# Layer 1 pipeline: output transposes alternate between two PSUM banks, and the per-step slot tables are rescheduled to match

A Trainium2 kernel in raw Bass, reviewed for correctness before it was run.

## The reference

~~~python
import numpy as np
import jax
import jax.numpy as jnp
def _softmax(x, axis=-1):
    return jax.nn.softmax(x, axis=axis)
def _gelu(x):
    return jax.nn.gelu(x, approximate=True)
def _silu(x):
    return jax.nn.silu(x)
def _sigmoid(x):
    return jax.nn.sigmoid(x)
def _layernorm(x, axis=-1, eps=1e-05):
    m = jnp.mean(x, axis=axis, keepdims=True)
    v = jnp.var(x, axis=axis, keepdims=True)
    return (x - m) / jnp.sqrt(v + eps)
def _scatter_add(tgt, idx, src, axis=0):
    return tgt.at[idx].add(src)
def _segment_sum(src, seg, n):
    return jax.ops.segment_sum(src, seg, n)
kernel_name = 'mk_adaln_d2_jaxref_r8_f45a03'
def setup_inputs(seed: int=0):
    np.random.seed(seed)
    _w = jnp.asarray
    def _L0_attn_setup():
        import jax, jax.numpy as jnp
        import numpy as np
        BH = 32
        BW = 32
        key = jax.random.key(seed)
        k1, k2, k3, k4 = jax.random.split(key, 4)
        B, S, K, N = (2, 256, 512, 512)
        data = jax.random.normal(k1, (B, S, K), dtype=jnp.float32)
        weight = jax.random.normal(k2, (N, K), dtype=jnp.float32) * 0.02
        bias = jax.random.normal(k3, (N,), dtype=jnp.float32) * 0.02
        Nb, Kb = (N // BH, K // BW)
        block_on = jax.random.uniform(k4, (Nb, Kb)) < 0.3
        mask = jnp.repeat(jnp.repeat(block_on, BH, axis=0), BW, axis=1).astype(jnp.int32)
        return {'data': data, 'mask': mask, 'weight': weight, 'bias': bias}
    _L0_attn_in = _L0_attn_setup()
    def _L0_ffn_setup():
        import jax, jax.numpy as jnp
        import numpy as np
        D_MODEL = 512
        D_HIDDEN = 1376
        RANK = 16
        BATCH, SEQ = (2, 256)
        def _matmul_lora(x, w, a, b, scale=1.0):
            out = jnp.einsum('bsd,hd->bsh', x, w)
            out = out + jnp.einsum('bsr,hr->bsh', jnp.einsum('bsd,rd->bsr', x, a), b) * scale
            return out
        key = jax.random.key(seed)
        ks = jax.random.split(key, 10)
        s = 0.02
        return {'x': jax.random.normal(ks[0], (BATCH, SEQ, D_MODEL), jnp.float32), 'gate_w': jax.random.normal(ks[1], (D_HIDDEN, D_MODEL), jnp.float32) * s, 'up_w': jax.random.normal(ks[2], (D_HIDDEN, D_MODEL), jnp.float32) * s, 'down_w': jax.random.normal(ks[3], (D_MODEL, D_HIDDEN), jnp.float32) * s, 'gate_a': jax.random.normal(ks[4], (RANK, D_MODEL), jnp.float32) * s, 'gate_b': jax.random.normal(ks[5], (D_HIDDEN, RANK), jnp.float32) * s, 'up_a': jax.random.normal(ks[6], (RANK, D_MODEL), jnp.float32) * s, 'up_b': jax.random.normal(ks[7], (D_HIDDEN, RANK), jnp.float32) * s, 'down_a': jax.random.normal(ks[8], (RANK, D_HIDDEN), jnp.float32) * s, 'down_b': jax.random.normal(ks[9], (D_MODEL, RANK), jnp.float32) * s}
    _L0_ffn_in = _L0_ffn_setup()
    _L0_c = _w((lambda *s: np.random.randn(*s).astype(np.float32) * 0.05)(1, 512))
    _L0_wmod = _w((lambda *s: np.random.randn(*s).astype(np.float32) * 0.05)(512, 6 * 512) * 512 ** (-0.5))
    def _L1_attn_setup():
        import jax, jax.numpy as jnp
        import numpy as np
        H = 512
        D_IN = 1024
        N = 16
        K = 4
        R = 32
        EPS = 1e-06
        def rms_forward(x, eps=EPS):
            xf = x.astype(jnp.float32)
            var = jnp.mean(xf * xf, axis=-1, keepdims=True)
            return (xf * jax.lax.rsqrt(var + eps)).astype(x.dtype)
        key = jax.random.key(seed)
        ks = jax.random.split(key, 10)
        s = 0.02
        hidden_states = jax.random.normal(ks[0], (2, 128, H), dtype=jnp.float32)
        W_in = jax.random.normal(ks[1], (2 * D_IN, H), dtype=jnp.float32) * s
        conv_w = jax.random.normal(ks[2], (D_IN, K), dtype=jnp.float32) * 0.2
        conv_b = jax.random.normal(ks[3], (D_IN,), dtype=jnp.float32) * 0.02
        W_x = jax.random.normal(ks[4], (R + 2 * N, D_IN), dtype=jnp.float32) * s
        W_dt = jax.random.normal(ks[5], (D_IN, R), dtype=jnp.float32) * s
        b_dt = jax.random.normal(ks[6], (D_IN,), dtype=jnp.float32) * 0.02
        A_log = jnp.log(jnp.broadcast_to(jnp.arange(1, N + 1, dtype=jnp.float32)[None, :], (D_IN, N)))
        D = jnp.ones((D_IN,), dtype=jnp.float32)
        W_out = jax.random.normal(ks[7], (H, D_IN), dtype=jnp.float32) * s
        return {'hidden_states': hidden_states, 'W_in': W_in, 'conv_w': conv_w, 'conv_b': conv_b, 'W_x': W_x, 'W_dt': W_dt, 'b_dt': b_dt, 'A_log': A_log, 'D': D, 'W_out': W_out}
    _L1_attn_in = _L1_attn_setup()
    def _L1_ffn_setup():
        import jax, jax.numpy as jnp
        import numpy as np
        R = 16
        ALPHA = 32
        SCALING = ALPHA / R
        E = 8
        TOP_K = 2
        key = jax.random.key(seed)
        ks = jax.random.split(key, 5)
        B, S, D = (4, 256, 512)
        x = jax.random.normal(ks[0], (B, S, D), dtype=jnp.float32)
        base_W = jax.random.normal(ks[1], (D, D), dtype=jnp.float32) * 0.02
        router_W = jax.random.normal(ks[2], (E, D), dtype=jnp.float32) * 0.02
        lora_A = jax.random.normal(ks[3], (E, D, R), dtype=jnp.float32) * 0.02
        lora_B = jax.random.normal(ks[4], (E, R, D), dtype=jnp.float32) * 0.02
        return {'x': x, 'base_W': base_W, 'router_W': router_W, 'lora_A': lora_A, 'lora_B': lora_B}
    _L1_ffn_in = _L1_ffn_setup()
    _L1_c = _w((lambda *s: np.random.randn(*s).astype(np.float32) * 0.05)(1, 512))
    _L1_wmod = _w((lambda *s: np.random.randn(*s).astype(np.float32) * 0.05)(512, 6 * 512) * 512 ** (-0.5))
    _d = {'L0_attn_data': _L0_attn_in['data'], 'L0_attn_mask': _L0_attn_in['mask'], 'L0_attn_weight': _L0_attn_in['weight'], 'L0_attn_bias': _L0_attn_in['bias'], 'L0_ffn_gate_w': _L0_ffn_in['gate_w'], 'L0_ffn_up_w': _L0_ffn_in['up_w'], 'L0_ffn_down_w': _L0_ffn_in['down_w'], 'L0_ffn_gate_a': _L0_ffn_in['gate_a'], 'L0_ffn_gate_b': _L0_ffn_in['gate_b'], 'L0_ffn_up_a': _L0_ffn_in['up_a'], 'L0_ffn_up_b': _L0_ffn_in['up_b'], 'L0_ffn_down_a': _L0_ffn_in['down_a'], 'L0_ffn_down_b': _L0_ffn_in['down_b'], 'L0_c': _L0_c, 'L0_wmod': _L0_wmod, 'L1_attn_W_in': _L1_attn_in['W_in'], 'L1_attn_conv_w': _L1_attn_in['conv_w'], 'L1_attn_conv_b': _L1_attn_in['conv_b'], 'L1_attn_W_x': _L1_attn_in['W_x'], 'L1_attn_W_dt': _L1_attn_in['W_dt'], 'L1_attn_b_dt': _L1_attn_in['b_dt'], 'L1_attn_A_log': _L1_attn_in['A_log'], 'L1_attn_D': _L1_attn_in['D'], 'L1_attn_W_out': _L1_attn_in['W_out'], 'L1_ffn_base_W': _L1_ffn_in['base_W'], 'L1_ffn_router_W': _L1_ffn_in['router_W'], 'L1_ffn_lora_A': _L1_ffn_in['lora_A'], 'L1_ffn_lora_B': _L1_ffn_in['lora_B'], 'L1_c': _L1_c, 'L1_wmod': _L1_wmod}
    _x0 = _d['L0_attn_data']
    _d['L0_attn_data'] = jax.random.normal(jax.random.fold_in(jax.random.key(seed), 1), (1, 2048, 512), dtype=_x0.dtype)
    del _x0
    return _d
def reference(L0_attn_data, L0_attn_mask, L0_attn_weight, L0_attn_bias, L0_ffn_gate_w, L0_ffn_up_w, L0_ffn_down_w, L0_ffn_gate_a, L0_ffn_gate_b, L0_ffn_up_a, L0_ffn_up_b, L0_ffn_down_a, L0_ffn_down_b, L0_c, L0_wmod, L1_attn_W_in, L1_attn_conv_w, L1_attn_conv_b, L1_attn_W_x, L1_attn_W_dt, L1_attn_b_dt, L1_attn_A_log, L1_attn_D, L1_attn_W_out, L1_ffn_base_W, L1_ffn_router_W, L1_ffn_lora_A, L1_ffn_lora_B, L1_c, L1_wmod):
    def _L0_attn_ref(data, mask, weight, bias):
        import jax, jax.numpy as jnp
        import numpy as np
        BH = 32
        BW = 32
        N, K = weight.shape
        Nb, Kb = (N // BH, K // BW)
        bm = mask.reshape(Nb, BH, Kb, BW).sum(axis=(1, 3)) > 0
        wb = weight.reshape(Nb, BH, Kb, BW) * bm[:, None, :, None].astype(weight.dtype)
        w = wb.reshape(N, K)
        out = jnp.einsum('bsk,nk->bsn', data, w) + bias
        return out
    def _L0_ffn_ref(x, gate_w, up_w, down_w, gate_a, gate_b, up_a, up_b, down_a, down_b):
        import jax, jax.numpy as jnp
        import numpy as np
        D_MODEL = 512
        D_HIDDEN = 1376
        RANK = 16
        BATCH, SEQ = (2, 256)
        def _matmul_lora(x, w, a, b, scale=1.0):
            out = jnp.einsum('bsd,hd->bsh', x, w)
            out = out + jnp.einsum('bsr,hr->bsh', jnp.einsum('bsd,rd->bsr', x, a), b) * scale
            return out
        gate = _matmul_lora(x, gate_w, gate_a, gate_b)
        up = _matmul_lora(x, up_w, up_a, up_b)
        hidden = jax.nn.silu(gate) * up
        out = _matmul_lora(hidden, down_w, down_a, down_b)
        return out
    def _L1_attn_ref(hidden_states, W_in, conv_w, conv_b, W_x, W_dt, b_dt, A_log, D, W_out):
        import jax, jax.numpy as jnp
        import numpy as np
        H = 512
        D_IN = 1024
        N = 16
        K = 4
        R = 32
        EPS = 1e-06
        def rms_forward(x, eps=EPS):
            xf = x.astype(jnp.float32)
            var = jnp.mean(xf * xf, axis=-1, keepdims=True)
            return (xf * jax.lax.rsqrt(var + eps)).astype(x.dtype)
        b, L, _ = hidden_states.shape
        proj = hidden_states @ W_in.T
        x, gate = (proj[..., :D_IN], proj[..., D_IN:])
        xpad = jnp.pad(x, ((0, 0), (K - 1, 0), (0, 0)))
        xc = conv_b
        for j in range(K):
            xc = xc + conv_w[:, j] * xpad[:, j:j + L, :]
        x = jax.nn.silu(xc)
        ssm = x @ W_x.T
        ts, Bm, Cm = (ssm[..., :R], ssm[..., R:R + N], ssm[..., R + N:])
        ts = rms_forward(ts)
        Bm = rms_forward(Bm)
        Cm = rms_forward(Cm)
        dt = jax.nn.softplus(ts @ W_dt.T + b_dt)
        A = -jnp.exp(A_log.astype(jnp.float32))
        def step(state, inp):
            dt_t, B_t, C_t, u_t = inp
            dA = jnp.exp(dt_t[..., None] * A)
            state = state * dA + (dt_t * u_t)[..., None] * B_t[:, None, :]
            y = jnp.einsum('bdn,bn->bd', state, C_t)
            return (state, y)
        init = jnp.zeros((b, D_IN, N), dtype=jnp.float32)
        xs = (dt.transpose(1, 0, 2), Bm.transpose(1, 0, 2), Cm.transpose(1, 0, 2), x.transpose(1, 0, 2))
        _, ys = jax.lax.scan(step, init, xs)
        y = ys.transpose(1, 0, 2) + x * D
        y = y * jax.nn.silu(gate)
        return y @ W_out.T
    def _L1_ffn_ref(x, base_W, router_W, lora_A, lora_B):
        import jax, jax.numpy as jnp
        import numpy as np
        R = 16
        ALPHA = 32
        SCALING = ALPHA / R
        E = 8
        TOP_K = 2
        base = jnp.einsum('bsd,od->bso', x, base_W)
        logits = jnp.einsum('bsd,ed->bse', x, router_W)
        probs = jax.nn.softmax(logits.astype(jnp.float32), axis=-1)
        top_vals, top_idx = jax.lax.top_k(probs, TOP_K)
        rw = top_vals / jnp.sum(top_vals, axis=-1, keepdims=True)
        w_dense = jnp.sum(jax.nn.one_hot(top_idx, E, dtype=rw.dtype) * rw[..., None], axis=-2).astype(x.dtype)
        mid = jnp.einsum('bsd,edr->bser', x, lora_A)
        mid = mid * w_dense[..., None]
        inc = jnp.einsum('bser,erd->bsd', mid, lora_B)
        return base + inc * SCALING
    x = L0_attn_data
    mod = (_silu(L0_c) @ L0_wmod).reshape(L0_c.shape[0], 6, 1, -1)
    sa, ca, ga, sb, cb, gb = (mod[:, 0], mod[:, 1], mod[:, 2], mod[:, 3], mod[:, 4], mod[:, 5])
    ga = (2 * (ga >= 0) - 1) * jnp.maximum(jnp.abs(ga), 0.25)
    gb = (2 * (gb >= 0) - 1) * jnp.maximum(jnp.abs(gb), 0.25)
    h = _layernorm(x, axis=-1) * (1 + ca) + sa
    x = x + ga * _L0_attn_ref(h, L0_attn_mask, L0_attn_weight, L0_attn_bias)
    h = _layernorm(x, axis=-1) * (1 + cb) + sb
    x = x + gb * _L0_ffn_ref(h, L0_ffn_gate_w, L0_ffn_up_w, L0_ffn_down_w, L0_ffn_gate_a, L0_ffn_gate_b, L0_ffn_up_a, L0_ffn_up_b, L0_ffn_down_a, L0_ffn_down_b)
    mod = (_silu(L1_c) @ L1_wmod).reshape(L1_c.shape[0], 6, 1, -1)
    sa, ca, ga, sb, cb, gb = (mod[:, 0], mod[:, 1], mod[:, 2], mod[:, 3], mod[:, 4], mod[:, 5])
    ga = (2 * (ga >= 0) - 1) * jnp.maximum(jnp.abs(ga), 0.25)
    gb = (2 * (gb >= 0) - 1) * jnp.maximum(jnp.abs(gb), 0.25)
    h = _layernorm(x, axis=-1) * (1 + ca) + sa
    x = x + ga * _L1_attn_ref(h, L1_attn_W_in, L1_attn_conv_w, L1_attn_conv_b, L1_attn_W_x, L1_attn_W_dt, L1_attn_b_dt, L1_attn_A_log, L1_attn_D, L1_attn_W_out)
    h = _layernorm(x, axis=-1) * (1 + cb) + sb
    x = x + gb * _L1_ffn_ref(h, L1_ffn_base_W, L1_ffn_router_W, L1_ffn_lora_A, L1_ffn_lora_B)
    return x
_drawn_inputs = setup_inputs
def setup_inputs(seed=0):
    import zlib
    import numpy as np
    out = dict(_drawn_inputs(seed))
    spreads = {'L1_attn_D': (1.0, 0.6)}
    factors = {'L0_attn_bias': 8.0,
     'L0_ffn_gate_a': 8.0,
     'L0_ffn_gate_b': 8.0,
     'L0_ffn_up_a': 8.0,
     'L0_ffn_up_b': 8.0,
     'L0_ffn_down_a': 8.0,
     'L0_ffn_down_b': 8.0,
     'L1_attn_W_in': 4.007,
     'L1_attn_conv_w': 3.401,
     'L1_attn_conv_b': 8.0,
     'L1_attn_W_x': 3.762,
     'L1_attn_W_dt': 8.0,
     'L1_attn_b_dt': 8.0,
     'L1_attn_A_log': 8.0,
     'L1_attn_W_out': 3.407,
     'L1_ffn_router_W': 5.074,
     'L1_ffn_lora_A': 4.37,
     'L1_ffn_lora_B': 4.352,
     'L1_ffn_base_W': 2.949}
    for name, (base, spread) in spreads.items():
        noise = np.random.default_rng([zlib.crc32(name.encode()), seed]).standard_normal(out[name].shape)
        drawn = base * np.exp(spread * noise) if base else spread * noise
        out[name] = jnp.asarray(drawn.astype(out[name].dtype))
    for name, factor in factors.items():
        out[name] = (out[name] * factor).astype(out[name].dtype)
    return out
~~~

## The kernel before

This version passed the check below.

Parts that the change does not touch are left out, as marked.

~~~python
from contextlib import ExitStack
from concourse import mybir
F32 = mybir.dt.float32
F16 = mybir.dt.float16
I32 = mybir.dt.int32
U32 = mybir.dt.uint32
ALU = mybir.AluOpType
ACT = mybir.ActivationFunctionType
X = mybir.AxisListType.X
P = 128
T = 2048
D = 512
KD = D // P
HID = 1376
KH = -(-HID // P)
LORA = 16
NB = D // 32
CH = 256
TT = CH // P
NCH = T // CH
DI = 1024
KI = DI // P
NS = 16
RDT = 32
TAPS = 4
NE = 8
ER = NE * LORA
RA = NE + ER
WS = 64.0
DG = 4
NDG = KI // DG
AHEAD = 3
STEPS = NDG * NS
LN_EPS = 1e-5
RMS_EPS = 1e-6
DTB_AT = {0: (4, 5), 1: (6, 7)}
YB_AT = {1: (4,), 2: (5,), 3: (6,), 4: (7,)}
GB_AT = {2: (4,), 3: (5, 6), 4: (7,)}
T3_AT = {4: (0,), 5: (1,)}
UB_AT = 6
XT_AT = {7: (0,), 8: (1,), 9: (2,), 11: (3,), 12: (4,), 13: (5,), 15: (6,), 16: (7,)}
WO_AT = {5: (0,), 6: (1,), 7: (2,), 9: (3,), 11: (4,), 12: (5,), 14: (6,), 16: (7,)}
YA_AT = {17: (0,), 18: (1,), 19: (2,), 20: (3,)}
WX_AT = 20
GA_AT = {21: (0,), 22: (1,), 26: (2,), 27: (3,)}
T4_AT = {21: (0,), 22: (1,)}
TSB_AT = 23
RA_AT = 24
DTA_AT = {24: (0, 1), 25: (2, 3)}
MID_AT = 27
BASE_AT = {25: (0,), 28: (1,), 29: (2,), 30: (3,)}
def hid_rows(m):
    return min(P, HID - m * P)
def value(k, per, j):
    return k * per + (j + 1)
def build(nc, A, out):
    with ExitStack() as ctx:
        def sb(name, shape, dt=F32, c=ctx):
            return c.enter_context(nc.sbuf_tensor(name, shape, dt))
        def ps(name, shape, c):
            return c.enter_context(nc.psum_tensor(name, shape, F32))
        def sems(names, c=ctx):
            return {n: c.enter_context(nc.semaphore(n)) for n in names.split()}
        x2_dram = nc.dram_tensor("x2_scratch", (T, D), F32, kind="Internal").ap()
        bt_dram = nc.dram_tensor("bt_scratch", (NCH, 1, NS * CH), F32, kind="Internal").ap()
# ... lines 66 to 76 left out
        ra_l = sb("ra_l", [P, KD, RA], F16)
        ident = sb("ident", [P, P])
        mhalf = sb("mhalf", [P, 8])
        epsilon = sb("epsilon", [P, TT])
# ... lines 81 to 86 left out
        W = {"wi_h": wi_h, "wi_l": wi_l, "wo_h": wo_h, "wo_l": wo_l, "ba_h": ba_h, "ba_l": ba_l, "lb_h": lb_h, "lb_l": lb_l,
# ... lines 88 to 112 left out
def setup(nc, A, W, c, sb, ps, sems):
    SLOTS = 3
# ... lines 115 to 135 left out
    S = sems("cvec_loaded silu_c_done silu_cb_done wmod_0 wmod_1 wmod_used mod_step mod_done "
# ... lines 137 to 140 left out
    NM = -(-HID // P)
# ... lines 142 to 170 left out
    N = len(pieces)
# ... lines 172 to 176 left out
    PRE = ("w0", "gate", "up", "down", "wout", "base", "lb")
    pre_no = {n: i + 1 for i, n in enumerate(n for n in range(N) if kinds[n] in PRE)}
    BIAS = ("w0", "gate", "up", "win", "base", "ra")
# ... lines 180 to 186 left out
    def _(sp):
        sp.dma_start(cvec[:], A["c"]).then_inc(S["cvec_loaded"], 16)
        sp.dma_start(blk32[:], A["blk32"]).then_inc(S["blk_loaded"], 16)
        for n, (kind, _, cols, rows, src, _) in enumerate(pieces):
# ... lines 191 to 202 left out
            if len(src.shape) == 3:
                dst = dst.rearrange("p (k n) -> p k n", k=src.shape[1])
            sp.dma_start(dst, src).then_inc(stage_in[n % SLOTS], 16)
            if n == 1:
                for r, name in enumerate(("gate", "up", "down")):
                    wa, wb = (D, HID) if name != "down" else (HID, D)
                    sp.dma_start(lora_a[32 * r:32 * r + LORA, 0:wa], A[name + "_a"]).then_inc(S["lora_loaded"], 16)
                    sp.dma_start(lora_b[32 * r:32 * r + LORA, 0:wb], A[name + "_b"]).then_inc(S["lora_loaded"], 16)
                sp.dma_start(W["ident"][:], A["ident"]).then_inc(W["const_loaded"], 16)
                sp.dma_start(bias_b[:], A["bias"].to_broadcast([P, D])).then_inc(S["bias_loaded"], 16)
    @block.tensor
# ... lines 214 to 302 left out
    def _(dve):
# ... lines 304 to 307 left out
        for l in range(2):
            last = nc.vector.tensor_copy(silu_cb[:, l], silu_c[:, l, :].unsqueeze(2).to_broadcast([P, KD, P]))
        last.then_inc(S["silu_cb_done"], 1)
        step = [0]
        def stepped(op):
# ... lines 313 to 315 left out
        def adaln(m):
            i, (l, q) = mod_no[m], m
            dve.wait_ge(S["wmod_used"], i + 1)
            if q in (2, 5):
# ... lines 320 to 323 left out
                stepped(nc.vector.tensor_scalar(dst, dst, 0.25, 1.0 / WS if l == 0 else 1.0, ALU.max, ALU.mult))
                nc.vector.scalar_tensor_tensor(dst, sgn[:], 1.0, dst, ALU.subtract, ALU.mult).then_inc(S["mod_done"], 1)
            else:
                ln = 2 * l + q // 3
# ... lines 328 to 330 left out
                else:
# ... lines 332 to 335 left out
                    op.then_inc(S["mod_done"], 1)
        def column_bias(kind, dst, tiles):
            src = columns[kind][:, 0:tiles * KD].rearrange("p (m k) -> p m k", k=KD)
            full = HID // P if kind != "win" else tiles
            nc.vector.tensor_reduce(dst[:, 0:full], src[:, 0:full], X, ALU.add).then_inc(W["bias_done"], 1)
            if full < tiles:
                rows = hid_rows(full)
# ... lines 343 to 404 left out
        dve.wait_ge(W["bias_done"], 6)
def products(pe, out, left, right, first=True, last=True):
    n = len(left)
    for k, ((lh, ll), (rh, rl)) in enumerate(zip(left, right)):
# ... lines 409 to 412 left out
def layer_0(nc, A, x2_dram, W, c, sb, ps, sems):
# ... lines 414 to 424 left out
    RING = 3
# ... lines 426 to 435 left out
    S = sems("x_loaded xb_done stats_done aggr_done veps_done rstd_done norm_done t_mm t_hi t_lo "
             "lin_mm o_used x1_done x1r_done gu_mm sil_done hid_done hid_hi hid_lo down_mm x2_done x2_stored met_dve met_pool", c)
    GU_LAG, HID_LAG = 3, 2
# ... lines 439 to 458 left out
    def _(pe):
        pe.wait_ge(W["const_loaded"], 16)
        def turn(e):
            for t in range(TT):
                pe.wait_ge(S["norm_done"], e * TT + (t + 1))
                pe.wait_ge(S["t_lo"], e * TT + (t + 1))
                for k in range(KD):
                    tr = pe.transpose(ps_t[:, t, k], xa[:, t, k * P:(k + 1) * P], W["ident"][:])
                tr.then_inc(S["t_mm"], 1)
        def linear(n, first):
            for t in range(TT):
# ... lines 470 to 475 left out
        def gate_up(k, m):
# ... lines 477 to 484 left out
            products(pe, dst[:, 1], [(W["u_h"][:, i, cols], W["u_l"][:, i, cols]) for i in range(KD)], right)\
                .then_inc(S["gu_mm"], 1)
        def down(k, t, last):
            pe.wait_ge(S["hid_lo"], k * KH + (KH + HID_LAG))
            pe.wait_ge(S["o_used"], k * (2 * TT) + ((1 if last else 3) + t))
            tok = slice(t * P, (t + 1) * P)
            left = [(hid_h[0:hid_rows(m), m, tok], hid_l[0:hid_rows(m), m, tok]) for m in range(KH)]
            right = [(W["d_h"][0:hid_rows(m), m], W["d_l"][0:hid_rows(m), m]) for m in range(KH)]
            products(pe, ps_o[:, t], left, right).then_inc(S["down_mm"], 1)
        turn(0)
        linear(0, True)
# ... lines 496 to 511 left out
    def _(act):
        def high(e, dst):
            for t in range(TT):
                act.wait_ge(S["t_mm"], e * TT + (t + 1))
                nc.scalar.activation(dst[:, :, t * P:(t + 1) * P], ps_t[:, t], ACT.Copy).then_inc(S["t_hi"], 1)
        def silu(k, m):
            rows = hid_rows(m)
# ... lines 519 to 524 left out
        def hidden_high(k, m):
# ... lines 526 to 529 left out
            nc.scalar.activation(hid_h[0:rows, m], hid[0:rows, m % RING], ACT.Copy).then_inc(S["hid_hi"], 1)
        def gate_ups(k, last):
            for m in range(KH):
                silu(k, m)
# ... lines 534 to 586 left out
    def _(dve):
# ... lines 588 to 613 left out
        def add_linear(n, first):
            for t in range(TT):
                dve.wait_ge(S["lin_mm"], n * TT + (t + 1))
                nc.vector.tensor_tensor(scaled[:], ps_o[:, t], ga, ALU.mult).then_inc(S["o_used"], 1)
                if first:
                    dve.wait_ge(S["o_used"], t + 1)
# ... lines 620 to 624 left out
                dve.wait_ge(S["x1_done"], n * TT + (t + 1))
        def add_swiglu(k, t, last):
            dve.wait_ge(S["down_mm"], k * TT + (t + 1 + TT))
            nc.vector.tensor_tensor(scaled[:], ps_o[:, t], gb, ALU.mult).then_inc(S["o_used"], 1)
            dve.wait_ge(S["o_used"], k * (2 * TT) + ((3 if last else 5) + t))
            dve.wait_ge(S["x1r_done"], k + 1)
            nc.vector.tensor_tensor(x1r[:, t], scaled[:], x1r[:, t], ALU.add).then_inc(S["x2_done"], 1)
# ... lines 632 to 664 left out
def layer_1(nc, A, x2_dram, bt_dram, out, W, c, sb, ps, sems):
# ... lines 666 to 730 left out
    S = sems("w1_loaded taps_done diag_done aexp_done aneg_done zeros_done bgh_done "
# ... lines 732 to 741 left out
    BQ = NS // 4
    LASTC = NCH - 1
    x2_v = x2_dram.rearrange("(c t p) d -> c p t d", p=P, t=TT)
    out_v = out.rearrange("a (c t p) d -> c p (a t) d", p=P, t=TT)
    USES = STEPS + NDG
# ... lines 747 to 755 left out
    def _(sp):
# ... lines 757 to 764 left out
        def spread_b(n, first):
# ... lines 766 to 768 left out
            for q in range(4):
                if not first:
                    sp.wait_ge(S["dbu_done"], (n - 1) * STEPS + (NS + BQ * q + BQ))
                sp.dma_start(b_all[:, BQ * q:BQ * q + BQ, :],
                             bt_dram[n][:, BQ * q * CH:(BQ * q + BQ) * CH].to_broadcast([P, BQ * CH])
                             .rearrange("p (s t) -> p s t", s=BQ)).then_inc(b_in[q], 16)
        def iteration(i, p, n, first, second):
            if n is not None:
                if first or second:
# ... lines 778 to 789 left out
        def store(p):
            sp.wait_ge(S["out_done"], value(p, TT, 1))
            sp.dma_start(out_v[p], x3[:]).then_inc(S["out_stored"], 16)
        load_xa(0)
# ... lines 794 to 802 left out
        sp.wait_ge(S["out_stored"], NCH * 16)
    def at_slot(table, s, lag=1):
        return table.get(s - lag, ())
    @block.tensor
    def _(pe):
        last_s = [None]
        def take_s(sem, val):
            if last_s[0] is not None:
                pe.wait_ge(*last_s[0])
            last_s[0] = (sem, val)
        def turn_in(n, t, t_mm, norm, lo):
            take_s(lo, n * TT + (t + 1))
            pe.wait_ge(norm, n * TT + (t + 1))
            for k in range(KD):
                tr = pe.transpose(ps_s[:, k * P:(k + 1) * P], xa[:, t, k * P:(k + 1) * P], W["ident"][:])
            tr.then_inc(t_mm, 1)
        h3 = [(h3_h[:, k], h3_l[:, k]) for k in range(KD)]
        def x_tile(n, m, first):
# ... lines 821 to 861 left out
        def turn_tsb(n):
# ... lines 863 to 865 left out
            for t in range(TT):
                tr = pe.transpose(ps_s[0:RDT + NS, t * P:(t + 1) * P], ssn[:, t, 0:RDT + NS], W["ident"][:])
            tr.then_inc(S["tsb_mm"], 1)
        def convolve(n, m):
            take_s(S["tanh_done"], value(n, KI, m))
            pe.wait_ge(S["xw_done"], n * (3 * KI) + (3 * m + 2))
            for tap in range(TAPS):
                mm = pe.matmul(ps_s[:, 0:CH], diag_t[:, m, tap], xw[:, m % 2, tap:tap + CH], start=(tap == 0),
                               stop=(tap == TAPS - 1))
            mm.then_inc(S["conv_done"], 1)
# ... lines 876 to 879 left out
        def init_acc(i, g, first):
            b = h_bank(i, use_of_init(g), first)
            pe.wait_ge(S["du_done"], i * NDG + (g + 1))
            for t in range(TT):
                for j in range(DG):
                    tr = pe.transpose(ps_h[:, b, t, j * P:(j + 1) * P], ab[:, j, t * P:(t + 1) * P], W["ident"][:])
            tr.then_inc(S["hT_done"], 1)
        def turn_h(i, s, first):
            b = h_bank(i, use_of_step(s), first)
            pe.wait_ge(S["scan_done"], value(i, STEPS, s))
            for t in range(TT):
                for j in range(DG):
                    tr = pe.transpose(ps_h[:, b, t, j * P:(j + 1) * P], h[:, s % 2, j, 1 + t * P:1 + (t + 1) * P], W["ident"][:])
            tr.then_inc(S["hT_done"], 1)
        def turn_y(i, m):
            take_s(S["y_done"], value(i, KI, m))
            if m % DG == 0:
                pe.wait_ge(S["hT_used"], i * USES + (use_of_step(NS - 1 if m == 0 else STEPS - 1) + 1))
            for t in range(TT):
                tr = pe.transpose(ps_s[:, t * P:(t + 1) * P], acc[:, t, m * P:(m + 1) * P], W["ident"][:])
            tr.then_inc(S["y_mm"], 1)
        def out_projection(p, q, first):
            t, part = q // 4, q % 4
            if t == 0:
                pe.wait_ge(S["y_lo"], p * KI + 2 * (part + 1))
            if q == 0:
                if not first:
                    pe.wait_ge(S["out_done"], p * TT)
            if q == 4:
                pe.wait_ge(S["x3_done"], p * TT + 1)
            tok = slice(t * P, (t + 1) * P)
            ks = range(2 * part, 2 * part + 2)
            mm = products(pe, ps_o[:], [(y_h[:, k, tok], y_l[:, k, tok]) for k in ks],
                          [(W["wo_h"][:, k], W["wo_l"][:, k]) for k in ks], part == 0, part == 3)
            if part == 3:
                mm.then_inc(S["wo_mm"], 1)
        def router(p):
            take_s(S["rl_done"], p + 1)
            for t in range(TT):
                tok = slice(t * P, (t + 1) * P)
                products(pe, ps_s[:, t * RA:(t + 1) * RA], [(h4_h[:, k, tok], h4_l[:, k, tok]) for k in range(KD)],
                         [(W["ra_h"][:, k], W["ra_l"][:, k]) for k in range(KD)], True, False)
                pe.matmul(ps_s[:, t * RA:(t + 1) * RA], W["ones"][:], W["rb_h"][:], start=False, stop=False)
                mm = pe.matmul(ps_s[:, t * RA:(t + 1) * RA], W["ones"][:], W["rb_l"][:], start=False, stop=True)
            mm.then_inc(S["ra_mm"], 1)
        def turn_mid(p):
            take_s(S["mid_lo"], p + 1)
            pe.wait_ge(S["mid_done"], p + 1)
            for t in range(TT):
                tr = pe.transpose(ps_s[:, t * P:(t + 1) * P], mid[:, t, :], W["ident"][:])
            tr.then_inc(S["mid_mm"], 1)
        def experts(p, q):
            t, part = q // 2, q % 2
            tok = slice(t * P, (t + 1) * P)
            left = [(h4_h[:, k, tok], h4_l[:, k, tok]) for k in range(KD)] + [(mid_h[:, t], mid_l[:, t])]
            right = [(W["ba_h"][:, k], W["ba_l"][:, k]) for k in range(KD)] + [(W["lb_h"][:], W["lb_l"][:])]
            if part == 0:
                if t == 0:
                    pe.wait_ge(S["x3_done"], p * TT + TT)
                else:
                    pe.wait_ge(S["out_done"], p * TT + 1)
                products(pe, ps_o[:], left[:2], right[:2], True, False)
                return
            pe.wait_ge(S["mid_lo"], p + 1)
            products(pe, ps_o[:], left[2:], right[2:], False, False)
            pe.matmul(ps_o[:], W["ones"][:], W["bb_h"][:], start=False, stop=False)
            pe.matmul(ps_o[:], W["ones"][:], W["bb_l"][:], start=False, stop=True).then_inc(S["base_mm"], 1)
        def iteration(i, p, n, first, second):
            for s in range(STEPS):
                if s == 0:
                    init_acc(i, 0, first)
                if s == UB_AT:
                    init_acc(i, 1, first)
                turn_h(i, s, first)
                for m in DTB_AT.get(s, ()):
                    dt_tile(i, m)
                if p is not None:
                    for m in YB_AT.get(s, ()):
                        turn_y(p, m)
                for m in GB_AT.get(s, ()):
                    gate_tile(i, m)
                if n is not None:
                    for t in T3_AT.get(s, ()):
                        turn_in(n, t, S["t3_mm"], S["norm_a"], S["t3_lo"])
                    for m in at_slot(XT_AT, s):
                        convolve(n, m)
                    for m in XT_AT.get(s, ()):
                        x_tile(n, m, False)
                if p is not None:
                    for q in WO_AT.get(s, ()):
                        out_projection(p, q, second)
                for m in YA_AT.get(s, ()):
                    turn_y(i, m)
                if n is not None and s == WX_AT:
                    wx(n)
                if p is not None:
                    for t in T4_AT.get(s, ()):
                        turn_in(p, t, S["t4_mm"], S["norm_b"], S["t4_lo"])
                if n is not None and s == TSB_AT:
                    turn_tsb(n)
                if n is not None and s < MID_AT - 1:
                    for m in GA_AT.get(s, ()):
                        gate_tile(n, m)
                if p is not None and s == RA_AT:
                    pe.wait_ge(S["t4_lo"], p * TT + TT)
                    router(p)
                if n is not None:
                    for m in DTA_AT.get(s, ()):
                        dt_tile(n, m)
                    if s >= MID_AT - 1:
                        for m in GA_AT.get(s, ()):
                            gate_tile(n, m)
                if p is not None and s == MID_AT:
                    turn_mid(p)
                if p is not None:
                    for q in BASE_AT.get(s, ()):
                        experts(p, q)
        pe.wait_ge(S["diag_done"], KI * TAPS)
        pe.wait_ge(S["w1_loaded"], 16 * 6)
# ... lines 999 to 1008 left out
        gate_tile(0, 1)
        for m in range(DG):
            dt_tile(0, m)
        gate_tile(0, 2)
        gate_tile(0, 3)
        iteration(0, None, 1, True, False)
        iteration(1, 0, 2, False, True)
        with pe.Fori(2, LASTC) as i:
            last_s[0] = (S["mid_lo"], i - 1)
            iteration(i, i - 1, i + 1, False, False)
        last_s[0] = (S["mid_lo"], LASTC - 1)
        iteration(LASTC, LASTC - 1, None, False, False)
        for m in range(DG, KI):
            turn_y(LASTC, m)
        for q in range(4 * TT):
            out_projection(LASTC, q, False)
        for t in range(TT):
            turn_in(LASTC, t, S["t4_mm"], S["norm_b"], S["t4_lo"])
        pe.wait_ge(S["t4_lo"], NCH * TT)
        router(LASTC)
        turn_mid(LASTC)
        for q in range(2 * TT):
            experts(LASTC, q)
    @block.scalar
    def _(act):
        def exps(i, s, first):
            g, st = s // NS, s % NS
            if not (first and s < AHEAD):
                act.wait_ge(S["scan_done"], scans_before(i, s))
            if not first:
                act.wait_ge(S["carry_done"], (i - 1) * STEPS + (s + 1))
            nc.scalar.activation(dbu[:, s % AHEAD, :, 0], carry[:, s, :], ACT.Copy)
            if st == 0:
                act.wait_ge(S["dt_done"], i * 2 + (g + 1))
            for j in range(DG):
                m = g * DG + j
                ex = nc.scalar.activation(da[:, s % AHEAD, j, 1:], dt[:, m], ACT.Exp, scale=a_neg[:, m, st:st + 1])
            ex.then_inc(S["exp_done"], 1)
            if not (first and s < 2):
                act.wait_ge(S["scan_done"], i * STEPS + (s - 1))
                nc.scalar.activation(carry[:, (s - 2) % STEPS, :], h[:, s % 2, :, CH], ACT.Copy).then_inc(S["carry_done"], 1)
        def high(n, t, mm, hi, dst):
            act.wait_ge(mm, n * TT + (t + 1))
            nc.scalar.activation(dst[:, :, t * P:(t + 1) * P], ps_s[:].rearrange("p (k q) -> p k q", k=KD), ACT.Copy)\
              .then_inc(hi, 1)
        def x_in(n, m, first):
# ... lines 1055 to 1064 left out
        def x_tanh(n, m, first):
# ... lines 1066 to 1071 left out
            nc.scalar.activation(cv[:, m % 2], ps_s[:, 0:CH], ACT.Identity, bias=bias)
            nc.scalar.activation(th[:, m % 2], ps_s[:, 0:CH], ACT.Tanh, bias=bias).then_inc(S["tanh_done"], 1)
        def u_high(n, m):
            act.wait_ge(S["u_done"], value(n, KI, m))
# ... lines 1076 to 1085 left out
        def dt_abs(n, m, first=False):
# ... lines 1087 to 1091 left out
            nc.scalar.activation(dt[:, m], ps_m[:, m % 2, 0:CH], ACT.Identity, bias=b_dt[:, m:m + 1])
            nc.scalar.activation(ab[:, m % DG], ps_m[:, m % 2, 0:CH], ACT.Abs, bias=b_dt[:, m:m + 1]).then_inc(S["dt_abs"], 1)
        def dt_log(n, g):
            act.wait_ge(S["dt_abs"], n * KI + (g + 1) * DG)
            nc.scalar.activation(ab[:], ab[:], ACT.Exp, scale=-1.0).then_inc(S["dt_exp"], 1)
            act.wait_ge(S["dt_exp"], n * 2 + (g + 1))
# ... lines 1098 to 1110 left out
        def tsb_in(n):
            act.wait_ge(S["tsb_mm"], n + 1)
            nc.scalar.activation(tsb[:], ps_s[0:RDT + NS, 0:CH], ACT.Copy).then_inc(S["tsb_done"], 1)
        def y_high(i, m):
            act.wait_ge(S["y_done"], value(i, KI, m))
            nc.scalar.activation(y_h[:, m], y32[:, m % 2], ACT.Copy).then_inc(S["y_hi"], 1)
        def router_in(p):
            act.wait_ge(S["ra_mm"], p + 1)
# ... lines 1119 to 1123 left out
        def mid_high(p):
            act.wait_ge(S["mid_mm"], p + 1)
            nc.scalar.activation(mid_h[:].rearrange("p t w -> p (t w)"), ps_s[:, 0:TT * P], ACT.Copy).then_inc(S["mid_hi"], 1)
        def iteration(i, p, n, first):
            for s in range(STEPS):
                exps(i, s, first)
                for m in at_slot(DTB_AT, s, 2):
                    dt_abs(i, m)
                if s == 4:
# ... lines 1133 to 1137 left out
                if p is not None:
                    for m in at_slot(YB_AT, s, 3):
                        y_high(p, m)
                for m in at_slot(GB_AT, s, 2):
                    gate_tanh(i, m)
                if n is not None:
                    for t in at_slot(T3_AT, s, 2):
                        high(n, t, S["t3_mm"], S["t3_hi"], h3_h)
                    for m in at_slot(XT_AT, s, 2):
                        x_in(n, m, False)
                    for m in at_slot(XT_AT, s, 3):
                        x_tanh(n, m, False)
                    for m in at_slot(XT_AT, s, 4):
                        u_high(n, m)
                for m in at_slot(YA_AT, s, 3):
                    y_high(i, m)
                if n is not None and s == WX_AT + 2:
                    ssm_in(n)
                if p is not None:
                    for t in at_slot(T4_AT, s, 2):
                        high(p, t, S["t4_mm"], S["t4_hi"], h4_h)
                if n is not None and s == TSB_AT + 2:
                    tsb_in(n)
                if p is not None and s == RA_AT + 2:
                    router_in(p)
                if n is not None:
                    for m in at_slot(GA_AT, s, 2):
                        gate_tanh(n, m)
                    for m in at_slot(DTA_AT, s, 2):
                        dt_abs(n, m)
                    if s == 28:
                        dt_log(n, 0)
                if p is not None and s == RA_AT + 3:
                    router_exp(p)
                if p is not None and s == MID_AT + 2:
                    mid_high(p)
        act.wait_ge(S["w1_loaded"], 16 * 6)
        nc.scalar.activation(a_neg[:], a_log[:], ACT.Exp).then_inc(S["aexp_done"], 1)
        act.wait_ge(S["aneg_done"], 1)
        act.wait_ge(S["bgh_done"], 1)
        act.wait_ge(S["zeros_done"], 3)
        for t in range(TT):
            high(0, t, S["t3_mm"], S["t3_hi"], h3_h)
# ... lines 1181 to 1187 left out
        gate_tanh(0, 1, True)
        for m in range(DG):
            dt_abs(0, m, True)
        gate_tanh(0, 2)
# ... lines 1192 to 1207 left out
    def _(pool):
        def db(i, s, first):
# ... lines 1210 to 1216 left out
            nc.gpsimd.tensor_tensor(dbu[:, s % AHEAD, :, 1:], dtu[:, g * DG:(g + 1) * DG],
                                    b_all[:, st, :].unsqueeze(1).to_broadcast([P, DG, CH]), ALU.mult).then_inc(S["dbu_done"], 1)
        def inv_std(n, aggr, ve, rs):
            pool.wait_ge(aggr, n * TT + TT)
# ... lines 1221 to 1226 left out
        def y_low(i, m):
            pool.wait_ge(S["y_hi"], value(i, KI, m))
            nc.gpsimd.tensor_tensor(y_l[:, m], y32[:, m % 2], y_h[:, m], ALU.subtract).then_inc(S["y_lo"], 1)
        def rms_pow(n):
            pool.wait_ge(S["me_done"], n * 2 + 2)
            nc.gpsimd.tensor_tensor(rms[:].rearrange("p t w -> p (t w)"), mse[:].rearrange("p t w -> p (t w)"),
                                    W["mhalf"][:, 0:TT * 3], ALU.pow).then_inc(S["rms_done"], 1)
        def dt_u(n, g):
            pool.wait_ge(S["dt_done"], n * 2 + (g + 1))
            grp = slice(g * DG, (g + 1) * DG)
            nc.gpsimd.tensor_tensor(dtu[:, grp], dt[:, grp], u[:, grp], ALU.mult).then_inc(S["dtu_done"], 1)
        def iteration(i, p, n, first):
            for s in range(STEPS):
                db(i, s, first)
                if p is not None:
                    for m in at_slot(YB_AT, s, 4):
                        y_low(p, m)
                if n is not None and s == 3:
                    inv_std(n, S["aggr_a"], S["veps_a"], S["rstd_a"])
                if s == 5:
                    dt_u(i, 1)
                if n is not None:
                    for m in at_slot(XT_AT, s, 5):
                        u_low(n, m)
                for m in at_slot(YA_AT, s, 4):
                    y_low(i, m)
                if p is not None and s == 19:
                    inv_std(p, S["aggr_b"], S["veps_b"], S["rstd_b"])
                if n is not None and s == 23:
                    rms_pow(n)
                if n is not None and s == 30:
                    dt_u(n, 0)
        inv_std(0, S["aggr_a"], S["veps_a"], S["rstd_a"])
        for m in range(KI):
            u_low(0, m)
        rms_pow(0)
        dt_u(0, 0)
        iteration(0, None, 1, True)
        iteration(1, 0, 2, False)
        with pool.Fori(2, LASTC) as i:
            iteration(i, i - 1, i + 1, False)
        iteration(LASTC, LASTC - 1, None, False)
        for m in range(DG, KI):
            y_low(LASTC, m)
        inv_std(LASTC, S["aggr_b"], S["veps_b"], S["rstd_b"])
    @block.vector
    def _(dve):
# ... lines 1274 to 1281 left out
        def add_state(i, s):
# ... lines 1283 to 1285 left out
            for t in range(TT):
                part = acc[:, t, g * DG * P:(g + 1) * DG * P]
                op = nc.vector.scalar_tensor_tensor(part, ps_h[:, use % 2, t], c_cur[:, t, st:st + 1], part,
                                                    ALU.mult, ALU.add)
            op.then_inc(S["hT_used"], 1)
        def start_acc(i, g, first):
            use = use_of_init(g)
            dve.wait_ge(S["hT_done"], value(i, USES, use))
            if not first:
                dve.wait_ge(S["y_mm"], (i - 1) * KI + (g + 1) * DG)
            for t in range(TT):
                cp = nc.vector.tensor_copy(acc[:, t, g * DG * P:(g + 1) * DG * P], ps_h[:, use % 2, t])
# ... lines 1298 to 1310 left out
        def normalise(n, src, rs, norm):
            dve.wait_ge(rs, n + 1)
            for t in range(TT):
                nc.vector.tensor_scalar(xa[:, t], src[:, t], mv[:, t, 0:1], rstd[:, t:t + 1], ALU.subtract, ALU.mult)\
                  .then_inc(norm, 1)
        def low(n, t, hi, lo, src, dst):
            dve.wait_ge(hi, n * TT + (t + 1))
            tok = slice(t * P, (t + 1) * P)
# ... lines 1319 to 1323 left out
        def make_sg(i, m, first=False):
            dve.wait_ge(S["gate_th"], value(i, KI, m))
            if not first:
                dve.wait_ge(S["y_done"], (i - 1) * KI + (m + 1))
            nc.vector.scalar_tensor_tensor(sg[:, m], th[:, m % 2], 1.0, zb[:, m % 2], ALU.add, ALU.mult).then_inc(S["gate_sg"], 1)
        def dt_add(n, g):
            dve.wait_ge(S["dt_ln"], n * 2 + (g + 1))
            grp = slice(g * DG, (g + 1) * DG)
            nc.vector.scalar_tensor_tensor(dt[:, grp], dt[:, grp], 0.0, ab[:], ALU.max, ALU.add).then_inc(S["dt_done"], 1)
        def mean_squares(n):
# ... lines 1334 to 1341 left out
            nc.vector.tensor_scalar(mse[:, :, 1:3], msq[:, :, 1:3], 1.0 / NS, RMS_EPS, ALU.mult, ALU.add).then_inc(S["me_done"], 1)
        def rms_apply(n):
            dve.wait_ge(S["rms_done"], n + 1)
            nc.vector.tensor_tensor(ssn[:, :, 0:RDT], ssm[:, :, 0:RDT], rms[:, :, 0:1].to_broadcast([P, TT, RDT]), ALU.mult)\
              .then_inc(S["ssn_done"], 1)
            nc.vector.tensor_tensor(ssn[:, :, RDT:].rearrange("p t (b s) -> p t b s", b=2),
                                    ssm[:, :, RDT:].rearrange("p t (b s) -> p t b s", b=2),
                                    rms[:, :, 1:3].unsqueeze(3).to_broadcast([P, TT, 2, NS]), ALU.mult).then_inc(S["ssn_done"], 1)
        def make_y(i, m, first):
            dve.wait_ge(S["y_mm"], value(i, KI, m))
            if not (first and m < 2):
                dve.wait_ge(S["y_lo"], i * KI + (m - 1))
            nc.vector.scalar_tensor_tensor(y32[:, m % 2], ps_s[:, 0:CH], 0.5, sg[:, m], ALU.mult, ALU.mult)\
              .then_inc(S["y_done"], 1)
        def add_out_projection(p, t):
            dve.wait_ge(S["wo_mm"], value(p, TT, t))
            dve.wait_ge(S["x3_loaded"], p * 16 + 16)
            nc.vector.scalar_tensor_tensor(x3[:, t], ps_o[:], 1.0 / WS, x3[:, t], ALU.mult, ALU.add).then_inc(S["x3_done"], 1)
        def choose(p):
            dve.wait_ge(S["rl_done"], p + 1)
            dve.sem_inc(S["met_dve"], 1)
            for t in range(TT):
                nc.vector.max(top[:, t], rl[:, t, 0:NE]).then_inc(S["top_done"], 1)
            for t in range(TT):
                dve.wait_ge(S["top_done"], p * TT + (t + 1))
# ... lines 1367 to 1396 left out
        def add_experts(p, t):
            dve.wait_ge(S["base_mm"], value(p, TT, t))
            nc.vector.scalar_tensor_tensor(x3[:, t], ps_o[:], 1.0 / WS, x3[:, t], ALU.mult, ALU.add).then_inc(S["out_done"], 1)
        def iteration(i, p, n, first, second):
            for s in range(STEPS):
# ... lines 1402 to 1414 left out
                if p is not None:
                    for m in at_slot(YB_AT, s):
                        make_y(p, m, False)
                if n is not None and s == 1:
                    dve.wait_ge(S["xa_loaded"], n * 16 + 16)
                    statistics(n, xa, S["stats_a"], S["aggr_a"])
                if n is not None and s == 2:
                    normalise(n, xa, S["rstd_a"], S["norm_a"])
                for m in at_slot(GB_AT, s):
                    make_sg(i, m, first)
                if n is not None:
                    for t in at_slot(T3_AT, s):
                        low(n, t, S["t3_hi"], S["t3_lo"], h3_h, h3_l)
                    for m in at_slot(XT_AT, s, 2):
                        make_u(n, m)
                if p is not None and s == 10:
                    add_out_projection(p, 0)
                if p is not None and s == 17:
                    add_out_projection(p, 1)
                    dve.wait_ge(S["x3_done"], p * TT + TT)
                    statistics(p, x3, S["stats_b"], S["aggr_b"])
                if p is not None and s == 18:
                    normalise(p, x3, S["rstd_b"], S["norm_b"])
                for m in at_slot(YA_AT, s):
                    make_y(i, m, first)
                if n is not None:
                    for m in at_slot(GA_AT, s):
                        make_sg(n, m)
                if n is not None and s == WX_AT + 1:
                    mean_squares(n)
                if n is not None and s == WX_AT + 2:
                    rms_apply(n)
                if p is not None:
                    for t in at_slot(T4_AT, s):
                        low(p, t, S["t4_hi"], S["t4_lo"], h4_h, h4_l)
                if p is not None and s == RA_AT + 1:
                    choose(p)
                if p is not None and s == RA_AT + 2:
                    weigh(p)
                if n is not None and s == 27:
                    dt_add(n, 0)
                if p is not None and s == MID_AT + 1:
                    mid_low(p)
                if p is not None:
                    for q in at_slot(BASE_AT, s):
                        if q % 2:
                            add_experts(p, q // 2)
        nc.vector.memset(da[:, :, :, 0], 0.0).then_inc(S["zeros_done"], 1)
        nc.vector.memset(hist[:], 0.0).then_inc(S["zeros_done"], 1)
        nc.vector.memset(carry[:], 0.0).then_inc(S["zeros_done"], 1)
        dve.wait_ge(S["w1_loaded"], 16 * 6)
        nc.vector.tensor_scalar(taps[:], taps_raw[:], 0.5, None, ALU.mult).then_inc(S["taps_done"], 1)
        dve.wait_ge(S["taps_done"], 1)
        for m in range(KI):
            for tap in range(TAPS):
                nc.vector.tensor_scalar(diag_t[:, m, tap], W["ident"][:], taps[:, m, tap:tap + 1], None, ALU.mult)\
                  .then_inc(S["diag_done"], 1)
        nc.vector.tensor_scalar(b_gh[:], W["b_in"][:, KI:], 0.5, None, ALU.mult).then_inc(S["bgh_done"], 1)
# ... lines 1473 to 1498 left out
        for t in range(TT):
            add_out_projection(LASTC, t)
        dve.wait_ge(S["x3_done"], NCH * TT)
        statistics(LASTC, x3, S["stats_b"], S["aggr_b"])
        normalise(LASTC, x3, S["rstd_b"], S["norm_b"])
# ... lines 1504 to 1510 left out
def kernel(**inputs):
# ... lines 1512 to 1514 left out
    I = {k: np.asarray(v) for k, v in inputs.items()}
    arrays = {
# ... lines 1517 to 1536 left out
        "expert": np.tile(np.arange(NE, dtype=np.float32), (P, 1)),
# ... lines 1538 to 1540 left out
    for name, a in arrays.items():
        a = np.ascontiguousarray(a)
        feed[f"in_{name}"] = a
        A[name] = nc.dram_tensor(f"in_{name}", a.shape, mybir.dt.from_np(a.dtype), kind="ExternalInput").ap()
# ... lines 1545 to 1548 left out
    out = nc.dram_tensor("out", (1, T, D), F32, kind="ExternalOutput").ap()
# ... lines 1550 to 1553 left out
~~~

## The change

The transposes of the scan output used to pass one after another through the shared scratch bank `ps_s`. Odd tiles now go through `ps_o`, which is idle in those slots, so one tile can be transposed while VectorE still reads the previous one. With `ps_s` less crowded, the convolution, output projection, router, time-step and expert stages move to slots where their inputs are ready. The lags on ScalarE, VectorE and GpSimd move with them, and each new `ps_o` hand-over gets its own semaphore wait.

~~~diff
--- before.py
+++ after.py
@@ -37,19 +37,19 @@
 YB_AT = {1: (4,), 2: (5,), 3: (6,), 4: (7,)}
 GB_AT = {2: (4,), 3: (5, 6), 4: (7,)}
 T3_AT = {4: (0,), 5: (1,)}
 UB_AT = 6
-XT_AT = {7: (0,), 8: (1,), 9: (2,), 11: (3,), 12: (4,), 13: (5,), 15: (6,), 16: (7,)}
-WO_AT = {5: (0,), 6: (1,), 7: (2,), 9: (3,), 11: (4,), 12: (5,), 14: (6,), 16: (7,)}
+XT_AT = {7: (0,), 8: (1,), 9: (2,), 11: (3,), 12: (4,), 13: (5,), 14: (6,), 15: (7,)}
+WO_AT = {5: (0,), 6: (1,), 7: (2,), 8: (3,), 10: (4, 5), 14: (6,), 16: (7,)}
 YA_AT = {17: (0,), 18: (1,), 19: (2,), 20: (3,)}
 WX_AT = 20
-GA_AT = {21: (0,), 22: (1,), 26: (2,), 27: (3,)}
+GA_AT = {21: (0,), 22: (1,), 27: (2,), 28: (3,)}
 T4_AT = {21: (0,), 22: (1,)}
-TSB_AT = 23
-RA_AT = 24
-DTA_AT = {24: (0, 1), 25: (2, 3)}
-MID_AT = 27
-BASE_AT = {25: (0,), 28: (1,), 29: (2,), 30: (3,)}
+RA_AT = 23
+TSB_AT = 24
+DTA_AT = {25: (0, 1), 26: (2, 3)}
+MID_AT = 26
+BASE_AT = {24: (0,), 28: (1,), 29: (2,), 30: (3,)}
 def hid_rows(m):
     return min(P, HID - m * P)
 def value(k, per, j):
     return k * per + (j + 1)
@@ -890,22 +890,29 @@
             for t in range(TT):
                 for j in range(DG):
                     tr = pe.transpose(ps_h[:, b, t, j * P:(j + 1) * P], h[:, s % 2, j, 1 + t * P:1 + (t + 1) * P], W["ident"][:])
             tr.then_inc(S["hT_done"], 1)
-        def turn_y(i, m):
-            take_s(S["y_done"], value(i, KI, m))
+        def turn_y(i, m, first=False):
+            dst = ps_o if m % 2 else ps_s
+            if m % 2 == 0:
+                take_s(S["y_done"], value(i, KI, m))
+            elif m % DG == 3:
+                pe.wait_ge(S["y_done"], i * KI + (m - 1))
+            elif m == 5:
+                pe.wait_ge(*((S["y_done"], DG) if first else (S["out_done"], i * TT)))
+            elif not first:
+                pe.wait_ge(S["x3_done"], i * TT)
             if m % DG == 0:
                 pe.wait_ge(S["hT_used"], i * USES + (use_of_step(NS - 1 if m == 0 else STEPS - 1) + 1))
             for t in range(TT):
-                tr = pe.transpose(ps_s[:, t * P:(t + 1) * P], acc[:, t, m * P:(m + 1) * P], W["ident"][:])
+                tr = pe.transpose(dst[:, t * P:(t + 1) * P], acc[:, t, m * P:(m + 1) * P], W["ident"][:])
             tr.then_inc(S["y_mm"], 1)
-        def out_projection(p, q, first):
+        def out_projection(p, q):
             t, part = q // 4, q % 4
             if t == 0:
                 pe.wait_ge(S["y_lo"], p * KI + 2 * (part + 1))
             if q == 0:
-                if not first:
-                    pe.wait_ge(S["out_done"], p * TT)
+                pe.wait_ge(S["y_done"], p * KI + KI)
             if q == 4:
                 pe.wait_ge(S["x3_done"], p * TT + 1)
             tok = slice(t * P, (t + 1) * P)
             ks = range(2 * part, 2 * part + 2)
@@ -927,16 +934,18 @@
             pe.wait_ge(S["mid_done"], p + 1)
             for t in range(TT):
                 tr = pe.transpose(ps_s[:, t * P:(t + 1) * P], mid[:, t, :], W["ident"][:])
             tr.then_inc(S["mid_mm"], 1)
-        def experts(p, q):
+        def experts(p, q, last=False):
             t, part = q // 2, q % 2
             tok = slice(t * P, (t + 1) * P)
             left = [(h4_h[:, k, tok], h4_l[:, k, tok]) for k in range(KD)] + [(mid_h[:, t], mid_l[:, t])]
             right = [(W["ba_h"][:, k], W["ba_l"][:, k]) for k in range(KD)] + [(W["lb_h"][:], W["lb_l"][:])]
             if part == 0:
-                if t == 0:
+                if t == 0 and last:
                     pe.wait_ge(S["x3_done"], p * TT + TT)
+                elif t == 0:
+                    pe.wait_ge(S["y_done"], p * KI + (KI + DG))
                 else:
                     pe.wait_ge(S["out_done"], p * TT + 1)
                 products(pe, ps_o[:], left[:2], right[:2], True, False)
                 return
@@ -954,9 +963,9 @@
                 for m in DTB_AT.get(s, ()):
                     dt_tile(i, m)
                 if p is not None:
                     for m in YB_AT.get(s, ()):
-                        turn_y(p, m)
+                        turn_y(p, m, second)
                 for m in GB_AT.get(s, ()):
                     gate_tile(i, m)
                 if n is not None:
                     for t in T3_AT.get(s, ()):
@@ -966,11 +975,11 @@
                     for m in XT_AT.get(s, ()):
                         x_tile(n, m, False)
                 if p is not None:
                     for q in WO_AT.get(s, ()):
-                        out_projection(p, q, second)
+                        out_projection(p, q)
                 for m in YA_AT.get(s, ()):
-                    turn_y(i, m)
+                    turn_y(i, m, first)
                 if n is not None and s == WX_AT:
                     wx(n)
                 if p is not None:
                     for t in T4_AT.get(s, ()):
@@ -1020,16 +1029,16 @@
         iteration(LASTC, LASTC - 1, None, False, False)
         for m in range(DG, KI):
             turn_y(LASTC, m)
         for q in range(4 * TT):
-            out_projection(LASTC, q, False)
+            out_projection(LASTC, q)
         for t in range(TT):
             turn_in(LASTC, t, S["t4_mm"], S["norm_b"], S["t4_lo"])
         pe.wait_ge(S["t4_lo"], NCH * TT)
         router(LASTC)
         turn_mid(LASTC)
         for q in range(2 * TT):
-            experts(LASTC, q)
+            experts(LASTC, q, True)
     @block.scalar
     def _(act):
         def exps(i, s, first):
             g, st = s // NS, s % NS
@@ -1146,9 +1155,9 @@
                     for m in at_slot(XT_AT, s, 2):
                         x_in(n, m, False)
                     for m in at_slot(XT_AT, s, 3):
                         x_tanh(n, m, False)
-                    for m in at_slot(XT_AT, s, 4):
+                    for m in at_slot(XT_AT, s, 5):
                         u_high(n, m)
                 for m in at_slot(YA_AT, s, 3):
                     y_high(i, m)
                 if n is not None and s == WX_AT + 2:
@@ -1164,9 +1173,9 @@
                     for m in at_slot(GA_AT, s, 2):
                         gate_tanh(n, m)
                     for m in at_slot(DTA_AT, s, 2):
                         dt_abs(n, m)
-                    if s == 28:
+                    if s == 29:
                         dt_log(n, 0)
                 if p is not None and s == RA_AT + 3:
                     router_exp(p)
                 if p is not None and s == MID_AT + 2:
@@ -1245,17 +1254,17 @@
                     inv_std(n, S["aggr_a"], S["veps_a"], S["rstd_a"])
                 if s == 5:
                     dt_u(i, 1)
                 if n is not None:
-                    for m in at_slot(XT_AT, s, 5):
+                    for m in at_slot(XT_AT, s, 6):
                         u_low(n, m)
                 for m in at_slot(YA_AT, s, 4):
                     y_low(i, m)
                 if p is not None and s == 19:
                     inv_std(p, S["aggr_b"], S["veps_b"], S["rstd_b"])
-                if n is not None and s == 23:
+                if n is not None and s == 24:
                     rms_pow(n)
-                if n is not None and s == 30:
+                if n is not None and s == 31:
                     dt_u(n, 0)
         inv_std(0, S["aggr_a"], S["veps_a"], S["rstd_a"])
         for m in range(KI):
             u_low(0, m)
@@ -1350,9 +1359,9 @@
         def make_y(i, m, first):
             dve.wait_ge(S["y_mm"], value(i, KI, m))
             if not (first and m < 2):
                 dve.wait_ge(S["y_lo"], i * KI + (m - 1))
-            nc.vector.scalar_tensor_tensor(y32[:, m % 2], ps_s[:, 0:CH], 0.5, sg[:, m], ALU.mult, ALU.mult)\
+            nc.vector.scalar_tensor_tensor(y32[:, m % 2], (ps_o if m % 2 else ps_s)[:, 0:CH], 0.5, sg[:, m], ALU.mult, ALU.mult)\
               .then_inc(S["y_done"], 1)
         def add_out_projection(p, t):
             dve.wait_ge(S["wo_mm"], value(p, TT, t))
             dve.wait_ge(S["x3_loaded"], p * 16 + 16)
@@ -1424,11 +1433,11 @@
                     make_sg(i, m, first)
                 if n is not None:
                     for t in at_slot(T3_AT, s):
                         low(n, t, S["t3_hi"], S["t3_lo"], h3_h, h3_l)
-                    for m in at_slot(XT_AT, s, 2):
+                    for m in at_slot(XT_AT, s, 3):
                         make_u(n, m)
-                if p is not None and s == 10:
+                if p is not None and s == 9:
                     add_out_projection(p, 0)
                 if p is not None and s == 17:
                     add_out_projection(p, 1)
                     dve.wait_ge(S["x3_done"], p * TT + TT)
@@ -1439,20 +1448,20 @@
                     make_y(i, m, first)
                 if n is not None:
                     for m in at_slot(GA_AT, s):
                         make_sg(n, m)
-                if n is not None and s == WX_AT + 1:
+                if n is not None and s == WX_AT + 2:
                     mean_squares(n)
-                if n is not None and s == WX_AT + 2:
+                if n is not None and s == WX_AT + 3:
                     rms_apply(n)
                 if p is not None:
                     for t in at_slot(T4_AT, s):
                         low(p, t, S["t4_hi"], S["t4_lo"], h4_h, h4_l)
                 if p is not None and s == RA_AT + 1:
                     choose(p)
                 if p is not None and s == RA_AT + 2:
                     weigh(p)
-                if n is not None and s == 27:
+                if n is not None and s == 28:
                     dt_add(n, 0)
                 if p is not None and s == MID_AT + 1:
                     mid_low(p)
                 if p is not None:
~~~

## The check

The check is the build for the chip, then a run in the instruction-level simulator with its race detector on. The run must end, and the outputs must be finite and agree with the reference within bounds. The ways it can end:

A. it passes
B. a data race: two accesses to the same memory (SBUF, PSUM or DRAM) that nothing orders, a PSUM bank conflict among them
C. a semaphore race: a wait that different increments can meet, or an increment or clear that is not ordered with a wait and can change what the wait sees
D. deadlock or hang: instructions wait on each other for ever, whether the build finds the cycle, the simulator stops, or the run times out
E. NaN or inf turns up in an output or on the way
F. wrong values: finite, but they differ from the reference by more than the check allows
G. a read of memory that was never written or still holds another tile's data, or an access out of bounds
H. the build refuses the kernel: no space, an operand or instruction that the hardware rules do not allow, or a check of the builder such as low-precision accumulation
I. the chip stops the program with an error

## The review, before the run

**`ps_o`, the main risk.** Uses in program order for a steady trip, with p = i-1:
- `turn_y(p,5)`, slot 2. The previous user is `experts(p-1,3)`, read by `add_experts`. The wait `out_done >= p*TT` covers it. For p = 0 no experts have run and the last reader is `make_y(0,3)`; `(S["y_done"], DG)` covers that, and `second` is passed as `first`.
- `turn_y(p,7)`, slot 4, waits `y_done >= p*KI+6`, so `make_y(p,5)` is done.
- `out_projection(p,0)`, slot 5, waits `p * KI + KI`, so `make_y(p,7)` is done. This replaces the old `out_done` wait, which `turn_y(p,5)` now carries.
- q=4, slot 10, waits `x3_done >= p*TT+1`, given by VectorE in slot 9 after q=3 in slot 8.
- `turn_y(i,1)`, slot 18, waits `x3_done >= i*TT`, which equals p*TT+TT. In trip 0 there is no earlier user.
- `turn_y(i,3)`, slot 20, waits `y_done >= i*KI+2`, so `make_y(i,1)` is done.
- `experts(p,0)`, slot 24, waits `p * KI + (KI + DG)`, which is i*KI+4. In the tail `last` selects `x3_done`, which is right because the projection is the previous user there.

No other writer enters `ps_o` between the parts of an accumulation group (slots 5–8, 10–16, 24–28, 29–30). That matters because a starting matmul clears the written bits of the whole bank (the Trainium skill, "PSUM — Partial Sum Buffer"). `make_y` picks the bank with the same `m % 2` as `turn_y`.

**`ps_s` chain.** Only even tiles call `take_s`. The order is y4, y6, T3, convolutions, y0, y2, wx, T4, router, tsb, mid, and each waits for its predecessor's release. `turn_mid` (slot 26) is still last, provided `gate_tile` stays off `ps_s`; gates 2 and 3 now follow it. The seed `(S["mid_lo"], i - 1)` then remains right at i=2, in later trips and at LASTC. Trip 0 ends on tsb, but trip 1 is unrolled and carries that Python state.

**Deadlock.** ScalarE slot s needs scan s-2, and PE slot s begins with `turn_h(s)`, which needs scan s. The tight places:
- `convolve(7)` on PE 16 needs `x_in`/`x_tanh` on ScalarE 17, which needs scan 15.
- `x_tanh(7)` on ScalarE 18 needs a buffer freed by `make_u(5)` on VectorE 16.
- `wx` on PE 20 needs `u_low(7)` on GpSimd 21, `u_high` on ScalarE 20 and `make_u` on VectorE 18.
- `rms_apply` on VectorE 23 needs `rms_pow` on GpSimd 24, which needs `mean_squares` on VectorE 22.
- router on PE 23 needs `low(p,1)` on VectorE 23, which needs ScalarE 24 and PE 22.
- `turn_tsb` on PE 24 needs `router_in` on ScalarE 25.
- `turn_mid` on PE 26 needs `tsb_in` on ScalarE 26 and `weigh` on VectorE 25, which needs `router_exp` on ScalarE 26.
- `dt_add` on VectorE 28 needs `dt_log` on ScalarE 29; `dt_u` on GpSimd 31 follows.
- `make_sg(n,3)` on VectorE 29 needs ScalarE 30, which needs scan 28.

None closes a cycle.

**`ps_m`, `th`, `zb`.** The sequence x0–x7, gate 0–1, dt 0–3, gate 2–3 is unchanged on PE and ScalarE, so waits built on that order still hold.

**Other reuse.** `xw` and `cv` keep a distance of two tiles. `y_h`/`y_l` for i are written only after `y_mm(i,0)`, which PE gives after `out_projection(p,7)`. `h4` is complete before the earlier `experts(p,0)`, since router waits for all of `t4_lo`. `choose` still follows T4 through `rl_done`.

**Counts, shapes and numerics.** Increments per trip are unchanged. `ps_o` is as wide as `x3[:, t]`, so 256 columns fit. The arithmetic is the same.

**Least trust.** The `dt_add(n, 0)` move to slot 28, because the ScalarE lines that refill `ab` with the skip term are not shown. Their consumer, `init_acc(i, 0)`, sits at slot 0 of the next trip, which leaves room.

A 87%, B 4%, C 1%, D 4%, E 0.5%, F 2%, G 0.5%, H 0.5%, I 0.5%.

Forecast: A

## The result

The version passed the check.

## Why

The riskiest part is `ps_o`, because odd tiles of `turn_y` now write a bank that the output projection and the experts also use. Every hand-over has a wait that names the last reader of the bank. In a looped trip, with p = i-1:

- `turn_y(p, 5)`, PE slot 2: the last reader is `add_experts` of the chunk before p, and `(S["out_done"], i * TT)` covers it. For p = 0 that value is 0 and would order nothing. `second` is therefore passed and `(S["y_done"], DG)` waits for `make_y(0, 3)`.
- `turn_y(p, 7)`, slot 4: `i * KI + (m - 1)` is p*KI+6, so `make_y(p, 5)` has read the bank.
- `out_projection(p, 0)`, slot 5: `pe.wait_ge(S["y_done"], p * KI + KI)` waits for `make_y(p, 7)`. Had the old `out_done` wait stayed alone, PE could in the tail have started a new group while VectorE still read tile 7 (not run). In a looped trip `turn_in(n, 1)`, earlier in slot 5, already waits through `take_s` for `t3_lo` from `low(n, 0)`, which stands after `make_y(p, 7)` in VectorE slot 5; trip LASTC and the tail have no such step. The `y_lo` wait at q=0 asks only for p*KI+2, and p*KI+8 comes only with part 3 in slot 8.
- q=4, slot 10: `x3_done` at p*TT+1 waits for `add_out_projection(p, 0)`.
- `turn_y(i, 1)`, slot 18: `x3_done` at i*TT equals p*TT+TT, so both halves of the projection have been read. In trip 0 the wait is skipped, and the bank has no earlier user of this layer in the lines printed.
- `turn_y(i, 3)`, slot 20: i*KI+2 waits for `make_y(i, 1)`.
- `experts(p, 0)`, slot 24: `p * KI + (KI + DG)` is i*KI+4, the read by `make_y(i, 3)`.

The tail needs the other branch of `experts`. With NCH = 8 and KI = 8, `y_done` ends at 64. For p = 7 the looped value would be 56 + 12 = 68, which nothing reaches, so PE would wait for ever (not run). `experts(LASTC, q, True)` selects `x3_done` at 16, which the two tail calls of `add_out_projection` reach.

No odd transpose falls between the first and last matmul of a group in `ps_o`. The groups are slots 5–8, 10–16 and then two between 24 and 30, while the odd tiles sit in slots 2, 4, 18 and 20. A transpose inside a group would have spoiled its partial sum.

On the reader's side, `(ps_o if m % 2 else ps_s)` in `make_y` uses the same parity as `dst` in `turn_y`.

For `ps_s`, only the even tiles of `turn_y` call `take_s`, so no odd tile enters that bank's chain. In the lines printed `turn_mid` stays the last user (slot 26, after tsb in slot 24). The loop seed `(S["mid_lo"], i - 1)` is therefore still the right value. Had tsb moved behind mid, the seed would have named the wrong release (not run).

The moved slots keep the order gates 0–1, dt 0–3, gates 2–3 on PE (21, 22, 25, 26, 27, 28) and on ScalarE (23, 24, 27, 28, 29, 30). The time-step chain is ScalarE 29, VectorE 28, GpSimd 31. The RMS chain is VectorE 22, GpSimd 24, VectorE 23. Neither closes a cycle in the lines printed.

The version before passed and so does this one, with the race detector on. That does not show which new waits were necessary: `turn_h` makes PE wait on `scan_done` in every slot, which may order some pairs already. The bodies of `gate_tile`, `dt_tile`, `x_in` and `make_u` are left out, so their buffer waits rest on the pass. No time was measured, so the gain is open.

## On a chip

The pass says nothing of speed, and no run on a chip is shown. The Trainium skill, "ScalarE: Activation LUTs", gives `Exp` a measured error of up to 165 ULP on trn2 for inputs in [1,2); the numerical margin on the chip is not shown by this result.

## The review in hindsight

The forecast was right. The step that decided it was the list of `ps_o` uses in program order, each paired with its last reader and a number, with trip 0, p = 0 and the tail taken separately. Those are the trips where a formula written for the loop can fail.

One real gap remains. The review showed that each new `ps_o` wait asks for enough, but its list of tight places for a deadlock contains none of them. The closest is PE slot 5. In code order `turn_y(p, 7)` in slot 4 comes first, then `out_projection(p, 0)` in slot 5, which waits for `make_y(p, 7)` on VectorE slot 5. That waits for `y_low(p, 5)` on GpSimd slot 6, which waits for `y_high(p, 5)` on ScalarE slot 5, which waits for `make_y(p, 5)` on VectorE slot 3. The chain ends at PE slot 2, so it closes no cycle in the lines printed.

The review also mentioned that `last` is right in the tail without adding that the looped value, 68 against a total of 64, would hang.

Its place of least trust, `dt_add(n, 0)`, depended on lines left out, and it said so.

## What to carry to other kernels

When a PSUM bank gets an additional user, list all its users in program order over a whole trip, and check that each wait names the last reader before it. Repeat the list for the first trip, the second and the tail, since a value can be trivially met in one, as `i * TT` is for p = 0, and unreachable in another, as `p * KI + (KI + DG)` is in the tail.

Check each new wait twice: that it asks for enough, and that what it asks for does not lie behind the waiter. Keep every other starting matmul or transpose out of a bank, in the quadrants that a group writes, between the first and last matmul of that group, because a starting matmul clears the written bits of the whole bank in the quadrants it writes.
